# A change to a kernel

A Trainium2 kernel in Tile for eight cores. Each change is traced through the code before it is run; then its result is given, and at the end why.

## The reference

~~~python
import numpy as np
import jax
import jax.numpy as jnp
def _softmax(x, axis=-1):
    return jax.nn.softmax(x, axis=axis)
def _gelu(x):
    return jax.nn.gelu(x, approximate=True)
def _silu(x):
    return jax.nn.silu(x)
def _sigmoid(x):
    return jax.nn.sigmoid(x)
def _layernorm(x, axis=-1, eps=1e-5):
    m = jnp.mean(x, axis=axis, keepdims=True)
    v = jnp.var(x, axis=axis, keepdims=True)
    return (x - m) / jnp.sqrt(v + eps)
def _scatter_add(tgt, idx, src, axis=0):
    return tgt.at[idx].add(src)
def _segment_sum(src, seg, n):
    return jax.ops.segment_sum(src, seg, n)
kernel_name = 'mk_conv_preact_d1_conv_nchw128_9bf02f'
def setup_float32(seed: int = 0):
    np.random.seed(seed)
    _w = jnp.asarray
    def _rec_inputs():
        import jax
        import jax.numpy as jnp
        _gk = jax.random.key(0)
        x = -0.000296 + 1 * jax.random.normal(jax.random.fold_in(_gk, 1), (160, 128, 32, 32), jnp.float32)
        return x
    x = _rec_inputs()
    def _L0_conv_setup():
        import jax, jax.numpy as jnp
        import numpy as np
        N = 5
        IN_CH = 128
        OUT_CH = 128
        K = 3
        STRIDE = 1
        PAD = 1
        RES_DENOS = (3.0, 5.0)
        def _ste_floor(v):
            return v + jax.lax.stop_gradient(jnp.floor(v) - v)
        key = jax.random.key(0)
        kx, ku = jax.random.split(key)
        D = IN_CH * OUT_CH * K * K
        x = jax.random.normal(kx, (160, IN_CH, 32, 32), dtype=jnp.float32)
        U = jax.random.normal(ku, (N, D), dtype=jnp.float32) * jnp.sqrt(2.0 / D).astype(jnp.float32)
        return {'x': x, 'U': U}
    _L0_conv_all = _L0_conv_setup()
    _L0_conv_in = {k: v for k, v in _L0_conv_all.items() if k in ('U', )}
    del _L0_conv_all
    return {
        "x": x,
        "L0_conv_U": _L0_conv_in["U"],
    }
def reference_float32(x, L0_conv_U):
    import jax
    import jax.numpy as jnp
    def _L0_conv_ref(x, U):
        import jax, jax.numpy as jnp
        import numpy as np
        N = 5
        IN_CH = 128
        OUT_CH = 128
        K = 3
        STRIDE = 1
        PAD = 1
        RES_DENOS = (3.0, 5.0)
        def _ste_floor(v):
            return v + jax.lax.stop_gradient(jnp.floor(v) - v)
        beta = jnp.max(U)
        alpha = jnp.min(U)
        s1 = (beta - alpha) / RES_DENOS[0]
        v1 = s1 * _ste_floor(U / s1)
        s2 = s1 / RES_DENOS[1]
        v2 = s2 * _ste_floor((U - v1) / s2)
        w = (v1 + v2).reshape(OUT_CH * N, IN_CH, K, K)
        B, C, H, W = x.shape
        xb = x.reshape(B // N, N * C, H, W)
        act = jax.lax.conv_general_dilated(xb, w, window_strides=(STRIDE, STRIDE), padding=[(PAD, PAD), (PAD, PAD)], dimension_numbers=('NCHW', 'OIHW', 'NCHW'), feature_group_count=N)
        b2, c2, h2, w2 = act.shape
        return act.reshape(b2 * N, c2 // N, h2, w2)
    def _gn(v, G=32, eps=1e-5):
        B_, C_, H_, W_ = v.shape
        g = v.reshape(B_, G, C_ // G, H_, W_)
        m = jnp.mean(g, axis=(2, 3, 4), keepdims=True)
        s = jnp.var(g, axis=(2, 3, 4), keepdims=True)
        return ((g - m) / jnp.sqrt(s + eps)).reshape(v.shape)
    def _ln_c(v, eps=1e-6):
        m = jnp.mean(v, axis=1, keepdims=True)
        s = jnp.var(v, axis=1, keepdims=True)
        return (v - m) / jnp.sqrt(s + eps)
    def _ln_t(v, eps=1e-5):
        m = jnp.mean(v, axis=-1, keepdims=True)
        s = jnp.var(v, axis=-1, keepdims=True)
        return (v - m) / jnp.sqrt(s + eps)
    def _to_tokens(v):
        B_, C_, H_, W_ = v.shape
        return v.reshape(B_, C_, H_ * W_).transpose(0, 2, 1)
    def _from_tokens(t, like):
        B_, C_, H_, W_ = like.shape
        return t.transpose(0, 2, 1).reshape(B_, C_, H_, W_)
    x = x + _L0_conv_ref(_gn(x), L0_conv_U)
    return x
def setup_inputs():
    return {k: jnp.asarray(v).astype(jnp.bfloat16) for k, v in setup_float32(0).items()}
def reference(**inputs):
    out = reference_float32(**{k: v.astype(jnp.float32) for k, v in inputs.items()})
    return jax.tree.map(lambda v: v.astype(jnp.bfloat16), out)
~~~

## The kernel

This version passes the check below.

~~~python
import concourse.bass as bass
import concourse.tile as tile
from concourse import mybir
from concourse.libnrt import get_dma_mask_from_physical, logical_to_physical_core_id, PhysicalAddress
from concourse.masks import make_identity
BF = mybir.dt.bfloat16
F32 = mybir.dt.float32
ET = mybir.EngineType
ALU = mybir.AluOpType
ACTF = mybir.ActivationFunctionType
AX = mybir.AxisListType
N_ARMS = 256
COUNTS = (4, 4, 4, 4, 5)
PAIR = 2
SLOTS = 4
MAGIC = 1.5 * 2.0**23
def input_shard_spec():
    return {}
def positions():
    return [(s, p) for s in range(5) for p in range(COUNTS[s])]
def image_of(rank, s, p):
    shared = 7 * COUNTS[s]
    if rank == 0:
        q = shared + p
    else:
        q = 7 * p + rank - 1
    if q >= 32 or (rank == 0 and p >= 32 - shared):
        return None
    return 5 * q + s
def messages():
    n = len(positions())
    groups, j = [], 0
    while j < n:
        k = min(PAIR, n - j)
        groups.append(list(range(j, j + k)))
        j += k
    return groups
def kernel(tc, ins, outs):
    nc = tc.nc
    x_d = ins["x"].rearrange("b c h w -> c b (h w)")
    u_d = ins["L0_conv_U"].rearrange("n (o k) -> n o k", o=128)
    out_d = outs[0].rearrange("b c h w -> c b (h w)")
    pos = positions()
    msgs = messages()
    n_pos = len(pos)
    with (
        tc.sbuf_pool(name="keep", bufs=1) as keep,
        tc.sbuf_pool(name="work", bufs=3) as work,
        tc.psum_pool(name="ps_t", bufs=3) as ps_t,
        tc.psum_pool(name="ps_c", bufs=4) as ps_c,
        tc.psum_pool(name="ps_s", bufs=1) as ps_s,
    ):
        recv = {
            (r, k): keep.tile([128, PAIR, 1024], BF, name=f"recv_{r}_{k}")
            for r in range(1, 8)
            for k in range(SLOTS)
        }
        xt = [keep.tile([128, len(g), 1024], BF, name=f"x_{m}") for m, g in enumerate(msgs)]
        where = {j: (m, i) for m, g in enumerate(msgs) for i, j in enumerate(g)}
        ut = [keep.tile([128, 1152], BF, name=f"u_{s}") for s in range(5)]
        wt = [keep.tile([128, 9, 128], BF, name=f"w_{s}") for s in range(5)]
        xp = [keep.tile([128, 34, 34], BF, name=f"xp_{i}") for i in range(4)]
        with tc.collective(
            replica_groups=[list(range(8))],
            shared_outs=[t[:] for t in recv.values()],
            sems=8 * SLOTS,
        ) as cc:
            arrived = {(r, k): cc.sems[(r - 1) * SLOTS + k] for r, k in recv}
            ack = cc.sems[7 * SLOTS :]
            for s in range(5):
                (nc.sync if s % 2 == 0 else nc.scalar).dma_start(out=ut[s][:], in_=u_d[s])
            ident = keep.tile([128, 128], BF, name="ident")
            make_identity(nc, ident[:])
            ones2 = keep.tile([2, 128], BF, name="ones2")
            nc.vector.memset(ones2[:], 1.0)
            half = keep.tile([128, 1], F32, name="half")
            nc.vector.memset(half[:], -0.5 + 2.0**-20)
            eps = keep.tile([128, 1], F32, name="eps")
            nc.vector.memset(eps[:], 1e-5)
            gmask = keep.tile([128, 128], F32, name="gmask")
            nc.vector.memset(gmask[:], 0.25)
            g3 = gmask[:].rearrange("p (g k) -> p g k", k=4)
            nc.gpsimd.affine_select(
                out=g3, in_=g3, pattern=[[-4, 32], [0, 4]], compare_op=ALU.is_ge,
                fill=0.0, base=0, channel_multiplier=1,
            )
            nc.gpsimd.affine_select(
                out=g3, in_=g3, pattern=[[4, 32], [0, 4]], compare_op=ALU.is_ge,
                fill=0.0, base=3, channel_multiplier=-1,
            )
            for t in xp:
                nc.gpsimd.memset(t[:], 0.0)
            for m, g in enumerate(msgs):
                for i, j in enumerate(g):
                    if any(image_of(r, *pos[j]) is None for r in range(8)):
                        nc.gpsimd.memset(xt[m][:, i, :], 0.0)
            for arm in tc.SwitchCoreId([ET.SP], n=N_ARMS):
                r = arm.logical % 8
                for j, (s, p) in enumerate(pos):
                    b = image_of(r, s, p)
                    if b is not None:
                        m, i = where[j]
                        nc.sync.dma_start(out=xt[m][:, i, :], in_=x_d[:, b, :])
            mx = keep.tile([128, 1152], BF, name="mx")
            mn = keep.tile([128, 1152], BF, name="mn")
            for eng, dst, op in ((nc.vector, mx, ALU.max), (nc.vector, mn, ALU.min)):
                eng.tensor_tensor(out=dst[:], in0=ut[0][:], in1=ut[1][:], op=op)
                for s in range(2, 5):
                    eng.tensor_tensor(out=dst[:], in0=dst[:], in1=ut[s][:], op=op)
            mm = keep.tile([128, 2], BF, name="mm")
            nc.vector.tensor_reduce(out=mm[:, 0:1], in_=mx[:], axis=AX.X, op=ALU.max)
            nc.vector.tensor_reduce(out=mm[:, 1:2], in_=mn[:], axis=AX.X, op=ALU.min, negate=True)
            pt = ps_s.tile([2, 128], F32, name="pt")
            nc.tensor.matmul(pt[:], lhsT=mm[:], rhs=ident[:], start=True, stop=True)
            rm = keep.tile([2, 1], BF, name="rm")
            nc.vector.tensor_reduce(out=rm[:], in_=pt[:], axis=AX.X, op=ALU.max)
            pr = ps_s.tile([128, 1], F32, name="pt")
            nc.tensor.matmul(pr[:], lhsT=ones2[:], rhs=rm[:], start=True, stop=True)
            s2 = keep.tile([128, 1], F32, name="s2")
            nc.vector.tensor_scalar(out=s2[:], in0=pr[:], scalar1=1.0 / 15.0, scalar2=None, op0=ALU.mult)
            inv = keep.tile([128, 1], F32, name="inv")
            nc.vector.reciprocal(out=inv[:], in_=s2[:])
            def weights(s):
                u3 = ut[s][:].rearrange("p (i t) -> p i t", t=9)
                for b in range(3):
                    pw = ps_t.tile([128, 3, 128], F32, name="pw")
                    for t in range(3):
                        nc.tensor.matmul(pw[:, t, :], lhsT=u3[:, :, 3 * b + t], rhs=ident[:], start=True, stop=True)
                    tf = work.tile([128, 3, 128], F32, name="tf")
                    nc.scalar.activation(out=tf[:], in_=pw[:], func=ACTF.Identity, bias=half[:], scale=inv[:])
                    nc.vector.tensor_scalar(
                        out=wt[s][:, 3 * b : 3 * b + 3, :], in0=tf[:], scalar1=MAGIC, scalar2=-MAGIC,
                        op0=ALU.add, op1=ALU.add,
                    )
            def stats(js):
                n = len(js)
                mv = work.tile([128, n, 2], F32, name="mv")
                for i, j in enumerate(js):
                    st = work.tile([128, 2, 6], F32, name="st")
                    m, k = where[j]
                    for h in range(2):
                        nc.vector.bn_stats(out=st[:, h, :], in_=xt[m][:, k, 512 * h : 512 * h + 512])
                    nc.vector.bn_aggr(out=mv[:, i, :], in_=st[:])
                sq = work.tile([128, n], F32, name="sq")
                nc.vector.tensor_tensor(out=sq[:], in0=mv[:, :, 0], in1=mv[:, :, 0], op=ALU.mult)
                nc.vector.tensor_tensor(out=mv[:, :, 1], in0=mv[:, :, 1], in1=sq[:], op=ALU.add)
                pg = ps_s.tile([128, n, 2], F32, name="pt")
                nc.tensor.matmul(pg[:], lhsT=gmask[:], rhs=mv[:], start=True, stop=True)
                gm = work.tile([128, n, 2], F32, name="gm")
                nc.vector.tensor_copy(out=gm[:], in_=pg[:])
                var = work.tile([128, n], F32, name="var")
                nc.vector.tensor_tensor(out=var[:], in0=gm[:, :, 0], in1=gm[:, :, 0], op=ALU.mult)
                nc.vector.tensor_tensor(out=var[:], in0=gm[:, :, 1], in1=var[:], op=ALU.subtract)
                rstd = work.tile([128, n], F32, name="rstd")
                nc.scalar.activation(out=var[:], in_=var[:], func=ACTF.Sqrt, bias=eps[:])
                nc.vector.reciprocal(out=rstd[:], in_=var[:])
                nb = work.tile([128, n], F32, name="nb")
                nc.vector.scalar_tensor_tensor(
                    out=nb[:], in0=gm[:, :, 0], scalar=-1.0, in1=rstd[:], op0=ALU.mult, op1=ALU.mult
                )
                return [(rstd[:, i : i + 1], nb[:, i : i + 1]) for i in range(n)]
            def conv(j, rstd, nb):
                s, _ = pos[j]
                m, k = where[j]
                xi = xt[m][:, k, :]
                pad = xp[j % len(xp)]
                nc.scalar.activation(
                    out=pad[:, 1:33, 1:33], in_=xi.rearrange("p (h w) -> p h w", w=32),
                    func=ACTF.Identity, bias=nb, scale=rstd,
                )
                for h in range(2):
                    ps = ps_c.tile([128, 512], F32, name="ps")
                    for t in range(9):
                        dy, dx = divmod(t, 3)
                        nc.tensor.matmul(
                            ps[:].rearrange("p (h w) -> p h w", w=32), lhsT=wt[s][:, t, :],
                            rhs=pad[:, 16 * h + dy : 16 * h + dy + 16, dx : dx + 32],
                            start=t == 0, stop=t == 8,
                        )
                    half_x = xi[:, 512 * h : 512 * h + 512]
                    nc.vector.scalar_tensor_tensor(
                        out=half_x, in0=ps[:], scalar=s2[:], in1=half_x, op0=ALU.mult, op1=ALU.add
                    )
            done = 0
            batches = [[0], [1, 2, 3]]
            j = 4
            while j < n_pos:
                k = min(4, n_pos - j)
                batches.append(list(range(j, j + k)))
                j += k
            ready_sets = set()
            for js in batches:
                norm = stats(js)
                for j, (a, b) in zip(js, norm):
                    if pos[j][0] not in ready_sets:
                        ready_sets.add(pos[j][0])
                        weights(pos[j][0])
                    conv(j, a, b)
            def images(r, m):
                return [image_of(r, *pos[j]) for j in msgs[m]]
            for arm in tc.SwitchCoreId([ET.Pool, ET.SP], n=N_ARMS):
                me = arm.logical % 8
                chip = arm.logical - me
                phys = lambda rank: PhysicalAddress.from_phys(
                    logical_to_physical_core_id(chip + rank, arm.node_id_4), node_id=arm.node_id_4
                )
                if me:
                    to = phys(0)
                    mask = get_dma_mask_from_physical(arm.pa.phys, to.phys)
                    for m in range(len(msgs)):
                        n = sum(b is not None for b in images(me, m))
                        if not n:
                            continue
                        if m >= SLOTS:
                            cc.wait_inc(ack[m % SLOTS], 1, block_collective=True)
                        k = m % SLOTS
                        cc.remote_dma(
                            recv[me, k][:, :n, :], xt[m][:, :n, :], remote_sem=arrived[me, k],
                            pid=to.pnc, routing_id=to.rid, dma_engine_mask=mask,
                        )
                else:
                    cc.wait_entry_barrier(synchronizes=[recv[1, 0][:]])
                    for m in range(len(msgs)):
                        for i, b in enumerate(images(0, m)):
                            if b is not None:
                                nc.sync.dma_start(out=out_d[:, b, :], in_=xt[m][:, i, :])
                        for r in range(1, 8):
                            bs = [b for b in images(r, m) if b is not None]
                            if not bs:
                                continue
                            k = m % SLOTS
                            frm = phys(r)
                            mask = get_dma_mask_from_physical(frm.phys, arm.pa.phys)
                            cc.wait_inc(arrived[r, k], mask.bit_count(), acquire=[recv[r, k][:]])
                            for i, b in enumerate(bs):
                                nc.sync.dma_start(out=out_d[:, b, :], in_=recv[r, k][:, i, :])
                            later = m + SLOTS
                            if later < len(msgs) and any(b is not None for b in images(r, later)):
                                back = get_dma_mask_from_physical(arm.pa.phys, frm.phys)
                                cc.remote_sem_update(
                                    ack[k], pid=frm.pnc, routing_id=frm.rid,
                                    dma_engine_mask=back & -back, release=[recv[r, k][:]],
                                )
~~~

## The check

Each version is built for the chip and then run in the instruction-level simulator with its race detector on. The run must end, and the outputs must be finite and agree with the reference within bounds. A version can fail by a data race, a semaphore race, a deadlock, NaN or inf, wrong values, a read of memory that it has not written, or a refusal by the build. The simulator fills memory that was never written with NaN and refuses most reads of bytes that still belong to an earlier tile. Tile gives a tile its slot at its first write; tiles of one tag take their slots in the order in which the code first writes them, while other ready work may be reordered; a deadlock over slots is found when the kernel is built.

## Change 1, to the kernel above

~~~diff
--- before.py
+++ after.py
@@ -10,67 +10,83 @@
 ACTF = mybir.ActivationFunctionType
 AX = mybir.AxisListType
 N_ARMS = 256
-COUNTS = (4, 4, 4, 4, 5)
-PAIR = 2
+COUNTS = (4, 4, 4, 5, 5)
 SLOTS = 4
 MAGIC = 1.5 * 2.0**23
+N_WARM = 24
 def input_shard_spec():
     return {}
-def positions():
-    return [(s, p) for s in range(5) for p in range(COUNTS[s])]
-def image_of(rank, s, p):
+POS = [(s, p) for s in range(5) for p in range(COUNTS[s])]
+FIRST = [sum(COUNTS[:s]) for s in range(5)]
+N_POS = len(POS)
+MSGS = [[0], [0], [1]] + [[j, j + 1] for j in range(2, N_POS, 2)]
+def image_of(rank, j):
+    s, p = POS[j]
     shared = 7 * COUNTS[s]
-    if rank == 0:
-        q = shared + p
-    else:
-        q = 7 * p + rank - 1
-    if q >= 32 or (rank == 0 and p >= 32 - shared):
+    q = shared + p if rank == 0 else 7 * p + rank - 1
+    if q >= 32:
         return None
     return 5 * q + s
-def messages():
-    n = len(positions())
-    groups, j = [], 0
-    while j < n:
-        k = min(PAIR, n - j)
-        groups.append(list(range(j, j + k)))
-        j += k
-    return groups
 def kernel(tc, ins, outs):
     nc = tc.nc
     x_d = ins["x"].rearrange("b c h w -> c b (h w)")
     u_d = ins["L0_conv_U"].rearrange("n (o k) -> n o k", o=128)
     out_d = outs[0].rearrange("b c h w -> c b (h w)")
-    pos = positions()
-    msgs = messages()
-    n_pos = len(pos)
     with (
         tc.sbuf_pool(name="keep", bufs=1) as keep,
         tc.sbuf_pool(name="work", bufs=3) as work,
         tc.psum_pool(name="ps_t", bufs=3) as ps_t,
         tc.psum_pool(name="ps_c", bufs=4) as ps_c,
         tc.psum_pool(name="ps_s", bufs=1) as ps_s,
+        tc.manual_schedule(engines={ET.PE, ET.Activation, ET.DVE, ET.SP, ET.Pool}),
     ):
         recv = {
-            (r, k): keep.tile([128, PAIR, 1024], BF, name=f"recv_{r}_{k}")
+            (r, k): keep.tile([128, 2, 1024], BF, name=f"recv_{r}_{k}")
             for r in range(1, 8)
             for k in range(SLOTS)
         }
-        xt = [keep.tile([128, len(g), 1024], BF, name=f"x_{m}") for m, g in enumerate(msgs)]
-        where = {j: (m, i) for m, g in enumerate(msgs) for i, j in enumerate(g)}
+        xt = []
+        for m, g in enumerate(MSGS):
+            shape = [128, 512] if m < 2 else [128, len(g) * 1024]
+            xt.append(keep.tile(shape, BF, name=f"x_{m}"))
+        def half_of(j, h):
+            if j == 0:
+                return xt[h][:, :]
+            m = 2 if j == 1 else 3 + (j - 2) // 2
+            k = 0 if j == 1 else (j - 2) % 2
+            return xt[m][:, 1024 * k + 512 * h : 1024 * k + 512 * h + 512]
+        def whole(j):
+            m = 2 if j == 1 else 3 + (j - 2) // 2
+            k = 0 if j == 1 else (j - 2) % 2
+            return xt[m][:, 1024 * k : 1024 * k + 1024]
         ut = [keep.tile([128, 1152], BF, name=f"u_{s}") for s in range(5)]
         wt = [keep.tile([128, 9, 128], BF, name=f"w_{s}") for s in range(5)]
         xp = [keep.tile([128, 34, 34], BF, name=f"xp_{i}") for i in range(4)]
         with tc.collective(
             replica_groups=[list(range(8))],
             shared_outs=[t[:] for t in recv.values()],
-            sems=8 * SLOTS,
+            sems=7 * SLOTS + 2,
         ) as cc:
             arrived = {(r, k): cc.sems[(r - 1) * SLOTS + k] for r, k in recv}
             ack = cc.sems[7 * SLOTS :]
-            for s in range(5):
-                (nc.sync if s % 2 == 0 else nc.scalar).dma_start(out=ut[s][:], in_=u_d[s])
-            ident = keep.tile([128, 128], BF, name="ident")
-            make_identity(nc, ident[:])
+            def load(j):
+                for arm in tc.SwitchCoreId([ET.SP], n=N_ARMS):
+                    for i in j:
+                        b = image_of(arm.logical % 8, i)
+                        if b is None:
+                            continue
+                        if i == 0:
+                            for h in range(2):
+                                nc.sync.dma_start(out=half_of(0, h), in_=x_d[:, b, 512 * h : 512 * h + 512])
+                        else:
+                            nc.sync.dma_start(out=whole(i), in_=x_d[:, b, :])
+            nc.sync.dma_start(out=ut[0][:], in_=u_d[0])
+            nc.scalar.dma_start(out=ut[1][:], in_=u_d[1])
+            nc.scalar.dma_start(out=ut[2][:], in_=u_d[2])
+            nc.scalar.dma_start(out=ut[4][:], in_=u_d[4])
+            nc.sync.dma_start(out=ut[3][:], in_=u_d[3])
+            warm = keep.tile([128, 512], BF, name="warm")
+            nc.vector.memset(warm[:], 0.0)
             ones2 = keep.tile([2, 128], BF, name="ones2")
             nc.vector.memset(ones2[:], 1.0)
             half = keep.tile([128, 1], F32, name="half")
@@ -79,6 +95,8 @@
             nc.vector.memset(eps[:], 1e-5)
             gmask = keep.tile([128, 128], F32, name="gmask")
             nc.vector.memset(gmask[:], 0.25)
+            ident = keep.tile([128, 128], BF, name="ident")
+            make_identity(nc, ident[:])
             g3 = gmask[:].rearrange("p (g k) -> p g k", k=4)
             nc.gpsimd.affine_select(
                 out=g3, in_=g3, pattern=[[-4, 32], [0, 4]], compare_op=ALU.is_ge,
@@ -90,85 +108,157 @@
             )
             for t in xp:
                 nc.gpsimd.memset(t[:], 0.0)
-            for m, g in enumerate(msgs):
-                for i, j in enumerate(g):
-                    if any(image_of(r, *pos[j]) is None for r in range(8)):
-                        nc.gpsimd.memset(xt[m][:, i, :], 0.0)
-            for arm in tc.SwitchCoreId([ET.SP], n=N_ARMS):
-                r = arm.logical % 8
-                for j, (s, p) in enumerate(pos):
-                    b = image_of(r, s, p)
-                    if b is not None:
-                        m, i = where[j]
-                        nc.sync.dma_start(out=xt[m][:, i, :], in_=x_d[:, b, :])
+            for j in range(N_POS):
+                if any(image_of(r, j) is None for r in range(8)):
+                    nc.gpsimd.memset(whole(j), 0.0)
+            root = keep.tile([128, 1], F32, name="root")
+            nc.scalar.activation(out=root[:], in_=eps[:], func=ACTF.Sqrt)
+            load(range(N_POS))
+            u3 = [u[:].rearrange("p (i t) -> p i t", t=9) for u in ut]
+            stage = {}
+            def w_turn(s, c):
+                pw = ps_t.tile([128, 3, 128], F32, name="pw")
+                for t in range(3):
+                    nc.tensor.matmul(pw[:, t, :], lhsT=u3[s][:, :, 3 * c + t], rhs=ident[:], start=True, stop=True)
+                stage[s, c] = pw
+            def w_scale(s, c):
+                tf = work.tile([128, 3, 128], F32, name="tf")
+                pw = stage.pop((s, c))
+                nc.scalar.activation(out=tf[:], in_=pw[:], func=ACTF.Identity, bias=half[:], scale=inv[:])
+                stage[s, c] = tf
+            def w_round(s, c):
+                tf = stage.pop((s, c))
+                nc.vector.tensor_scalar(
+                    out=wt[s][:, 3 * c : 3 * c + 3, :], in0=tf[:], scalar1=MAGIC, scalar2=-MAGIC,
+                    op0=ALU.add, op1=ALU.add,
+                )
+            def bn(j, mv, i):
+                st = work.tile([128, 2, 6], F32, name="st")
+                for h in range(2):
+                    nc.vector.bn_stats(out=st[:, h, :], in_=half_of(j, h))
+                nc.vector.bn_aggr(out=mv[:, i, :], in_=st[:])
+            def second_moment(mv, n):
+                sq = work.tile([128, n], F32, name="sq")
+                nc.vector.tensor_tensor(out=sq[:], in0=mv[:, :, 0], in1=mv[:, :, 0], op=ALU.mult)
+                nc.vector.tensor_tensor(out=mv[:, :, 1], in0=mv[:, :, 1], in1=sq[:], op=ALU.add)
+            def spread(mvs, n):
+                pg = ps_s.tile([128, n, 2], F32, name="pt")
+                for i, mv in enumerate(mvs):
+                    nc.tensor.matmul(pg[:], lhsT=gmask[:], rhs=mv[:], start=i == 0, stop=i == len(mvs) - 1)
+                return pg
+            def norm_of(pg, n):
+                gm = work.tile([128, n, 2], F32, name="gm")
+                nc.vector.tensor_copy(out=gm[:], in_=pg[:])
+                var = work.tile([128, n], F32, name="var")
+                nc.vector.tensor_tensor(out=var[:], in0=gm[:, :, 0], in1=gm[:, :, 0], op=ALU.mult)
+                nc.vector.tensor_tensor(out=var[:], in0=gm[:, :, 1], in1=var[:], op=ALU.subtract)
+                nc.vector.tensor_scalar(out=var[:], in0=var[:], scalar1=0.0, scalar2=None, op0=ALU.max)
+                std = work.tile([128, n], F32, name="std")
+                nc.scalar.activation(out=std[:], in_=var[:], func=ACTF.Sqrt, bias=eps[:])
+                rstd = work.tile([128, n], F32, name="rstd")
+                nc.vector.reciprocal(out=rstd[:], in_=std[:])
+                nb = work.tile([128, n], F32, name="nb")
+                nc.vector.scalar_tensor_tensor(
+                    out=nb[:], in0=gm[:, :, 0], scalar=-1.0, in1=rstd[:], op0=ALU.mult, op1=ALU.mult
+                )
+                return [(rstd[:, i : i + 1], nb[:, i : i + 1]) for i in range(n)]
+            def normalise(j, ab):
+                pad = xp[j % len(xp)]
+                if j == 0:
+                    for h in range(2):
+                        nc.scalar.activation(
+                            out=pad[:, 1 + 16 * h : 17 + 16 * h, 1:33],
+                            in_=half_of(0, h).rearrange("p (h w) -> p h w", w=32),
+                            func=ACTF.Identity, bias=ab[1], scale=ab[0],
+                        )
+                else:
+                    nc.scalar.activation(
+                        out=pad[:, 1:33, 1:33], in_=whole(j).rearrange("p (h w) -> p h w", w=32),
+                        func=ACTF.Identity, bias=ab[1], scale=ab[0],
+                    )
+            for i in range(N_WARM):
+                pd = ps_c.tile([128, 512], F32, name="ps")
+                nc.tensor.matmul(pd[:], lhsT=warm[:, :128], rhs=warm[:], start=True, stop=True)
+            for c in range(3):
+                w_turn(0, c)
             mx = keep.tile([128, 1152], BF, name="mx")
             mn = keep.tile([128, 1152], BF, name="mn")
-            for eng, dst, op in ((nc.vector, mx, ALU.max), (nc.vector, mn, ALU.min)):
-                eng.tensor_tensor(out=dst[:], in0=ut[0][:], in1=ut[1][:], op=op)
-                for s in range(2, 5):
-                    eng.tensor_tensor(out=dst[:], in0=dst[:], in1=ut[s][:], op=op)
+            for s in range(1, 5):
+                for dst, op in ((mx, ALU.max), (mn, ALU.min)):
+                    a = ut[0] if s == 1 else dst
+                    nc.vector.tensor_tensor(out=dst[:], in0=a[:], in1=ut[s][:], op=op)
+            for n in (576, 288):
+                for dst, op in ((mx, ALU.max), (mn, ALU.min)):
+                    nc.vector.tensor_tensor(out=dst[:, :n], in0=dst[:, :n], in1=dst[:, n : 2 * n], op=op)
             mm = keep.tile([128, 2], BF, name="mm")
-            nc.vector.tensor_reduce(out=mm[:, 0:1], in_=mx[:], axis=AX.X, op=ALU.max)
-            nc.vector.tensor_reduce(out=mm[:, 1:2], in_=mn[:], axis=AX.X, op=ALU.min, negate=True)
-            pt = ps_s.tile([2, 128], F32, name="pt")
+            nc.vector.tensor_reduce(out=mm[:, 0:1], in_=mx[:, :288], axis=AX.X, op=ALU.max)
+            nc.vector.tensor_reduce(out=mm[:, 1:2], in_=mn[:, :288], axis=AX.X, op=ALU.min, negate=True)
+            junk = keep.tile([128, 512], BF, name="junk")
+            mv0 = []
+            for h in range(2):
+                mv = keep.tile([128, 1, 2], F32, name=f"mv0_{h}")
+                nc.scalar.activation(
+                    out=junk[:], in_=half_of(0, h), func=ACTF.Identity, scale=1.0 / 1024, accum_out=mv[:, 0, 0:1]
+                )
+                nc.scalar.activation(
+                    out=junk[:], in_=half_of(0, h), func=ACTF.Square, scale=1.0 / 32, accum_out=mv[:, 0, 1:2]
+                )
+                mv0.append(mv)
+            pg = spread(mv0, 1)
+            pt = ps_c.tile([2, 128], F32, name="ps")
             nc.tensor.matmul(pt[:], lhsT=mm[:], rhs=ident[:], start=True, stop=True)
+            norm = {0: norm_of(pg, 1)[0]}
+            normalise(0, norm[0])
             rm = keep.tile([2, 1], BF, name="rm")
             nc.vector.tensor_reduce(out=rm[:], in_=pt[:], axis=AX.X, op=ALU.max)
-            pr = ps_s.tile([128, 1], F32, name="pt")
+            pr = ps_c.tile([128, 1], F32, name="ps")
             nc.tensor.matmul(pr[:], lhsT=ones2[:], rhs=rm[:], start=True, stop=True)
             s2 = keep.tile([128, 1], F32, name="s2")
             nc.vector.tensor_scalar(out=s2[:], in0=pr[:], scalar1=1.0 / 15.0, scalar2=None, op0=ALU.mult)
             inv = keep.tile([128, 1], F32, name="inv")
             nc.vector.reciprocal(out=inv[:], in_=s2[:])
-            def weights(s):
-                u3 = ut[s][:].rearrange("p (i t) -> p i t", t=9)
-                for b in range(3):
-                    pw = ps_t.tile([128, 3, 128], F32, name="pw")
-                    for t in range(3):
-                        nc.tensor.matmul(pw[:, t, :], lhsT=u3[:, :, 3 * b + t], rhs=ident[:], start=True, stop=True)
-                    tf = work.tile([128, 3, 128], F32, name="tf")
-                    nc.scalar.activation(out=tf[:], in_=pw[:], func=ACTF.Identity, bias=half[:], scale=inv[:])
-                    nc.vector.tensor_scalar(
-                        out=wt[s][:, 3 * b : 3 * b + 3, :], in0=tf[:], scalar1=MAGIC, scalar2=-MAGIC,
-                        op0=ALU.add, op1=ALU.add,
-                    )
-            def stats(js):
-                n = len(js)
-                mv = work.tile([128, n, 2], F32, name="mv")
-                for i, j in enumerate(js):
-                    st = work.tile([128, 2, 6], F32, name="st")
-                    m, k = where[j]
-                    for h in range(2):
-                        nc.vector.bn_stats(out=st[:, h, :], in_=xt[m][:, k, 512 * h : 512 * h + 512])
-                    nc.vector.bn_aggr(out=mv[:, i, :], in_=st[:])
-                sq = work.tile([128, n], F32, name="sq")
-                nc.vector.tensor_tensor(out=sq[:], in0=mv[:, :, 0], in1=mv[:, :, 0], op=ALU.mult)
-                nc.vector.tensor_tensor(out=mv[:, :, 1], in0=mv[:, :, 1], in1=sq[:], op=ALU.add)
-                pg = ps_s.tile([128, n, 2], F32, name="pt")
-                nc.tensor.matmul(pg[:], lhsT=gmask[:], rhs=mv[:], start=True, stop=True)
-                gm = work.tile([128, n, 2], F32, name="gm")
-                nc.vector.tensor_copy(out=gm[:], in_=pg[:])
-                var = work.tile([128, n], F32, name="var")
-                nc.vector.tensor_tensor(out=var[:], in0=gm[:, :, 0], in1=gm[:, :, 0], op=ALU.mult)
-                nc.vector.tensor_tensor(out=var[:], in0=gm[:, :, 1], in1=var[:], op=ALU.subtract)
-                rstd = work.tile([128, n], F32, name="rstd")
-                nc.scalar.activation(out=var[:], in_=var[:], func=ACTF.Sqrt, bias=eps[:])
-                nc.vector.reciprocal(out=rstd[:], in_=var[:])
-                nb = work.tile([128, n], F32, name="nb")
-                nc.vector.scalar_tensor_tensor(
-                    out=nb[:], in0=gm[:, :, 0], scalar=-1.0, in1=rstd[:], op0=ALU.mult, op1=ALU.mult
-                )
-                return [(rstd[:, i : i + 1], nb[:, i : i + 1]) for i in range(n)]
-            def conv(j, rstd, nb):
-                s, _ = pos[j]
-                m, k = where[j]
-                xi = xt[m][:, k, :]
+            for c in range(3):
+                w_scale(0, c)
+                w_round(0, c)
+            steps = [[] for _ in range(2 * N_POS)]
+            box = {}
+            def later(k, f, *a):
+                steps[k].append(lambda: f(*a))
+            def bn_into(key, js, i):
+                if i == 0:
+                    box[key] = work.tile([128, len(js), 2], F32, name="mv")
+                bn(js[i], box[key], i)
+                if i == len(js) - 1:
+                    second_moment(box[key], len(js))
+            def finish(key, js):
+                pg = spread([box[key]], len(js))
+                for j, ab in zip(js, norm_of(pg, len(js))):
+                    norm[j] = ab
+            def norm_late(j):
+                normalise(j, norm[j])
+            later(0, bn_into, "one", [1], 0)
+            later(1, finish, "one", [1])
+            later(1, norm_late, 1)
+            for n in range((N_POS - 2) // 2):
+                a, b = 2 * n + 2, 2 * n + 3
+                k = 4 * n if n else 1
+                later(k, bn_into, n, [a, b], 0)
+                later(k + 1, bn_into, n, [a, b], 1)
+                later(k + 2, finish, n, [a, b])
+                later(k + 2, norm_late, a)
+                later(4 * n + 3 if n else 4, norm_late, b)
+            for s in range(1, 5):
+                for c in range(3):
+                    k = 2 * FIRST[s] - 6 + c
+                    later(k, w_turn, s, c)
+                    later(k, w_scale, s, c)
+                    later(k + 1, w_round, s, c)
+            for j in range(N_POS):
+                s, _ = POS[j]
                 pad = xp[j % len(xp)]
-                nc.scalar.activation(
-                    out=pad[:, 1:33, 1:33], in_=xi.rearrange("p (h w) -> p h w", w=32),
-                    func=ACTF.Identity, bias=nb, scale=rstd,
-                )
                 for h in range(2):
+                    for f in steps[2 * j + h]:
+                        f()
                     ps = ps_c.tile([128, 512], F32, name="ps")
                     for t in range(9):
                         dy, dx = divmod(t, 3)
@@ -177,27 +267,25 @@
                             rhs=pad[:, 16 * h + dy : 16 * h + dy + 16, dx : dx + 32],
                             start=t == 0, stop=t == 8,
                         )
-                    half_x = xi[:, 512 * h : 512 * h + 512]
+                    half_x = half_of(j, h)
                     nc.vector.scalar_tensor_tensor(
                         out=half_x, in0=ps[:], scalar=s2[:], in1=half_x, op0=ALU.mult, op1=ALU.add
                     )
-            done = 0
-            batches = [[0], [1, 2, 3]]
-            j = 4
-            while j < n_pos:
-                k = min(4, n_pos - j)
-                batches.append(list(range(j, j + k)))
-                j += k
-            ready_sets = set()
-            for js in batches:
-                norm = stats(js)
-                for j, (a, b) in zip(js, norm):
-                    if pos[j][0] not in ready_sets:
-                        ready_sets.add(pos[j][0])
-                        weights(pos[j][0])
-                    conv(j, a, b)
+            def store(src, bs, m):
+                if m < 2:
+                    nc.sync.dma_start(out=out_d[:, bs[0], 512 * m : 512 * m + 512], in_=src)
+                elif len(bs) == 2 and (bs[1] - bs[0]) > 0 and m > 2:
+                    step = bs[1] - bs[0]
+                    nc.sync.dma_start(
+                        out=out_d[:, bs[0] : bs[1] + 1 : step, :], in_=src.rearrange("p (k n) -> p k n", k=2)
+                    )
+                else:
+                    for i, b in enumerate(bs):
+                        nc.sync.dma_start(out=out_d[:, b, :], in_=src[:, 1024 * i : 1024 * i + 1024])
             def images(r, m):
-                return [image_of(r, *pos[j]) for j in msgs[m]]
+                return [b for b in (image_of(r, j) for j in MSGS[m]) if b is not None]
+            def size(r, m):
+                return 512 if m < 2 else 1024 * len(images(r, m))
             for arm in tc.SwitchCoreId([ET.Pool, ET.SP], n=N_ARMS):
                 me = arm.logical % 8
                 chip = arm.logical - me
@@ -207,37 +295,37 @@
                 if me:
                     to = phys(0)
                     mask = get_dma_mask_from_physical(arm.pa.phys, to.phys)
-                    for m in range(len(msgs)):
-                        n = sum(b is not None for b in images(me, m))
+                    for m in range(len(MSGS)):
+                        n = size(me, m)
                         if not n:
                             continue
-                        if m >= SLOTS:
-                            cc.wait_inc(ack[m % SLOTS], 1, block_collective=True)
+                        if m >= SLOTS and m % 2 == 0:
+                            cc.wait_inc(ack[m // 2 % 2], 1, block_collective=True)
                         k = m % SLOTS
                         cc.remote_dma(
-                            recv[me, k][:, :n, :], xt[m][:, :n, :], remote_sem=arrived[me, k],
-                            pid=to.pnc, routing_id=to.rid, dma_engine_mask=mask,
+                            recv[me, k][:].rearrange("p k n -> p (k n)")[:, :n], xt[m][:, :n],
+                            remote_sem=arrived[me, k], pid=to.pnc, routing_id=to.rid, dma_engine_mask=mask,
                         )
                 else:
                     cc.wait_entry_barrier(synchronizes=[recv[1, 0][:]])
-                    for m in range(len(msgs)):
-                        for i, b in enumerate(images(0, m)):
-                            if b is not None:
-                                nc.sync.dma_start(out=out_d[:, b, :], in_=xt[m][:, i, :])
+                    for m in range(len(MSGS)):
+                        bs = images(0, m)
+                        if bs:
+                            for i, b in enumerate(bs):
+                                store(xt[m][:, :512] if m < 2 else xt[m][:, 1024 * i : 1024 * i + 1024], [b], m)
                         for r in range(1, 8):
-                            bs = [b for b in images(r, m) if b is not None]
+                            bs = images(r, m)
                             if not bs:
                                 continue
                             k = m % SLOTS
                             frm = phys(r)
                             mask = get_dma_mask_from_physical(frm.phys, arm.pa.phys)
                             cc.wait_inc(arrived[r, k], mask.bit_count(), acquire=[recv[r, k][:]])
-                            for i, b in enumerate(bs):
-                                nc.sync.dma_start(out=out_d[:, b, :], in_=recv[r, k][:, i, :])
-                            later = m + SLOTS
-                            if later < len(msgs) and any(b is not None for b in images(r, later)):
+                            store(recv[r, k][:].rearrange("p k n -> p (k n)")[:, : size(r, m)], bs, m)
+                            if m % 2 == 1 and m + SLOTS - 1 < len(MSGS) and images(r, m + SLOTS - 1):
                                 back = get_dma_mask_from_physical(arm.pa.phys, frm.phys)
                                 cc.remote_sem_update(
-                                    ack[k], pid=frm.pnc, routing_id=frm.rid,
-                                    dma_engine_mask=back & -back, release=[recv[r, k][:]],
+                                    ack[m // 2 % 2], pid=frm.pnc, routing_id=frm.rid,
+                                    dma_engine_mask=back & -back,
+                                    release=[recv[r, k - 1][:], recv[r, k][:]],
                                 )
~~~

### Trace

1. Hunks in order.
   - Constants: COUNTS becomes (4,4,4,5,5), giving 22 positions, with MSGS = [0],[0],[1],[2,3]…[20,21], 13 messages. `image_of` takes j.
   - `manual_schedule` for five engines. The x tiles become 2-D: x_0 and x_1 hold 512 columns each, x_2 holds 1024, the rest 2048. Collective sems become 30.
   - Loads move into `load`. New `warm`, `root`, and memsets of `whole(j)`.
   - Weights split into w_turn, w_scale and w_round. Stats split into bn, spread and norm_of. Position 0 gets its sums from ACT `accum_out`. pt and pr move to tag "ps" in ps_c.
   - `steps` interleave this work with the conv halves.
   - `store`, `images` (now filtered), `size`, and one ack per pair of slots.

2. Coverage. FIRST = 0, 4, 8, 12, 17. Rank 0: for s<3, q = 28..31; for s=3,4, shared is 35, so all are None. Ranks 1..7: q = 7p+rank-1; for p=4 this is 28..34, so ranks 1..4 hold 28..31 and ranks 5..7 get None. Every q from 0 to 31 is owned exactly once in each set.

3. Does the manual order close a cycle at the start? PE issues 24 warm matmuls over the four "ps" slots, then three turns into three "pw" slots, then two spread matmuls, pt and pr. DVE does mx/mn, mm, norm_of(0), rm, s2, inv. ACT does root, four accum passes, Sqrt, normalise(0), then the scales. The spread needs the ACT sums, which need only loads. pt needs mm, earlier on DVE. The Sqrt needs var, and pr needs rm, written after norm_of. The scales need inv. Nothing points backward. "ps" reuse by pt waits on earlier warm matmuls of the same queue. Banks: 3+4+1 = 8, exactly all.

4. Values of position 0. `scale=1.0 / 1024` summed over two 512-column halves gives the channel mean, and Square at 1/32 gives x²/1024. The two spread matmuls, start on the first and stop on the second, add the halves; gmask averages four channels. mv0 has two separate keep tiles, each fully written by its two accum outputs. The Trainium skill says the accumulator output is the fp32 sum along the free dim. It closes on that.

5. The reduction: `for n in (576, 288)` folds 1152 to 576 to 288, and both tensor_reduces read `[:, :288]`. In-place operands coincide exactly with in0, and in1 is disjoint. Correct.

6. Steps. Position 1: bn at 0, finish and normalise at 1, conv at 2. Pair n=0 (2,3): bn at 1 and 2, finish at 3, normalise 2 at 3 (conv at 4), normalise 3 at 4 (conv at 6). Pair n=1 (4,5): 4, 5, 6; normalise 4 at 6 into xp[0], whose conv 0 ended at step 1; normalise 5 at 7; convs at 8 and 10. Last, n=9 (20,21): k=36..39, convs at 40 and 42. Weights s=1 start at k=2 and finish rounding at 5, before step 8; s=4 starts at 28 and rounds by 31, before step 34. Every norm and weight is produced before its conv reads it.

7. Slots under that order. mv: "one" is consumed at step 1 while box[0] opens in the same step after it; at most two are live of three. rstd/nb of pair n live from 4n+2 to 4n+3, and the next group opens at 4n+6. tf: a scale at k, its round at k+1, so at most two are live. pw is consumed in its own step. The single "pt" slot in ps_s is freed by tensor_copy directly after each spread. No waiting cycle appears.

8. Acks. A worker waits at m=4 on ack[0], m=6 on ack[1], m=8 ack[0], m=10 ack[1], m=12 ack[0]. Rank 0 sends at m=1 ack[0] (for 4), m=3 ack[1] (for 6), m=5 ack[0], m=7 ack[1], m=9 ack[0]; m=11 gives 14, beyond 13. Each ack releases recv slots k-1 and k, the two slots used next by m+3 and m+4. Can the second ack[0] precede consumption of the first? It needs arrival of message 5, sent after the wait at 4. One increment meets one wait, and arrived[r,k] reuse is behind the same ack.

9. Memory written before reading. None positions are 12..21 for some rank, all reached through `whole(j)` with j ≥ 12, memset before the load, on overlapping tiles whose order Tile tracks. x_0 and x_1 are loaded on every rank, since p=0 of set 0 is never None.

10. Does the sent prefix match the filtered image list? The sender copies `xt[m][:, :n]` with n from `size`, that is 1024 × the number of non-None images. This is right only if a None lies after the valid ones in a pair. Last pair [20,21], ranks 5..7: 20 is (4,3), valid; 21 is (4,4), None. The prefix is position 20, correct.

11. Pair [16,17], message 10. Position 16 is (3,4), position 17 is (4,0). For rank 5: q of 16 is 28+4 = 32, None; q of 17 is 4, b = 24. `images(5,10)` = [24], size 1024, so the send is `xt[10][:, :1024]`. By `k = (j - 2) % 2`, position 16 sits at columns 0..1023 and position 17 at 1024..2047. The columns sent are those of the None position.

12. What lands: `whole(16)` was memset to 0 and not loaded on that rank. Its mean and variance are 0, the bias is 0, the normalised pad is 0, and conv plus residual is 0. Rank 0 waits for arrival, then `store` with one image takes the else branch and writes columns 0..1023 of recv to out_d[:, 24, :]. Ranks 6 and 7 do the same for images 29 and 34. Position 17's result on those ranks is never sent. Three images of 160 come out as zeros where the reference holds x plus a convolution of order one.

13. Other `store` cases: same-set pairs differ by 35 for workers, so the stepped slice names exactly two rows. For ranks 1..4 in [16,17] the difference is negative and the else branch stores each. Rank 0 with [12,13] onward has empty lists. These are sound.

14. Weighing: the space, ordering and semaphore checks closed. The pair that straddles sets 3 and 4 fails on every schedule, with finite zeros in images 24, 29 and 34. No race, hang or NaN is seen ahead of it. The forecast is wrong values.

Verdict before the run: it gives wrong values (chance of passing: 4 in 100).

### Result

The version gave wrong values.

~~~text
AssertionError: relative error 1.372809e-01 > 2e-2
assert 0.1372808578079449 < 0.02
~~~

## Trying a fix

Steps 11 and 12 found it: three zero images of 160 give about sqrt(3/160) = 0.137, matching 0.1372808578079449 against 0.02. The source slice `xt[m][:, :n]` must start at the first held image. Rank 0's lists never have a hole in front, so only the sender needs mending.

~~~diff
--- before.py
+++ after.py
@@ -303,6 +303,7 @@
                             cc.wait_inc(ack[m // 2 % 2], 1, block_collective=True)
                         k = m % SLOTS
+                        lo = 1024 if image_of(me, MSGS[m][0]) is None else 0
                         cc.remote_dma(
-                            recv[me, k][:].rearrange("p k n -> p (k n)")[:, :n], xt[m][:, :n],
+                            recv[me, k][:].rearrange("p k n -> p (k n)")[:, :n], xt[m][:, lo : lo + n],
                             remote_sem=arrived[me, k], pid=to.pnc, routing_id=to.rid, dma_engine_mask=mask,
                         )
~~~

Ranks 5 to 7 now send columns 1024 to 2047 of message 10, the result of position 17, and rank 0 stores them as images 24, 29 and 34. In every other message the offset is 0. Sizes, slots and acks are unchanged, and the earlier run reached the comparison without a race. The remaining risk is a small numerical error hidden under the zeros. Chance of passing: 94 in 100.

The patched version passed the check.

The pass confirms that starting the sent slice at the held image cures the fault in the simulator; the patched version was not run on a chip. No order is added and no part of the change is given up. Rank 0's own `for i, b in enumerate(bs)` still takes a column from a filtered index, harmless under these COUNTS, and would need mending if one of its pairs began with a missing image and its second image were present.

## Why change 1 failed

`size` counts images, and a count serves as a prefix only if the images present come first in the message. Before the change the sender took a prefix too, but on ranks 1 to 7 the only missing position was the last, (4, 4), alone in its message. The new COUNTS put a second one in front of set 4. A chip would send the same wrong columns, since only index arithmetic decides it.

The trace in hindsight. Step 11 decided it, with step 12 following it to the output; both hold. Step 7 says "rstd/nb of pair n live from 4n+2 to 4n+3", but for n = 0 `k` is 1, so they live from 3 to 4; the next `finish` is at 6, so its conclusion holds. The patched version keeps the schedule, slots and ack pairing of steps 3 to 9, and its pass settles those for the simulator only.

To carry over. When a change regroups items that may be absent on some ranks into shared messages, list for each rank which members of each group are absent, and check that what is sent covers exactly the present members, in the order in which the receiver stores them. A count gives only the length: the start must be that of the first present member, and a gap between present members needs separate sends or a receiver that skips it.
